# A change to a kernel

A Trainium2 kernel in raw Bass. Each change is traced through the code before it is run; then its result is given, and at the end why.

## The inputs

From the reference program:

~~~python
kernel_name = 'mk_xattn_ffn_d2_seqx_r8_b9f777'
~~~

The reference program's inputs, by name, type and shape:

~~~text
x: float32 [4, 256, 128]
ctx_1024: float32 [4, 256, 128]
L0_xattn_w_cq: float32 [128]
L0_xattn_b_cq: float32 []
L0_xattn_w_c: float32 [128]
L0_xattn_b_c: float32 []
L0_xattn_w_q: float32 [128]
L0_xattn_b_q: float32 []
L0_xattn_W_l: float32 [128, 512]
L0_xattn_b_l: float32 [128]
L0_ffn_Wg: float32 [128, 8]
L0_ffn_W1: float32 [8, 128, 256]
L0_ffn_W2: float32 [8, 128, 256]
L0_ffn_W3: float32 [8, 256, 128]
L1_xattn_W_q: float32 [128, 128]
L1_xattn_W_k: float32 [128, 128]
L1_xattn_W_v: float32 [128, 128]
L1_xattn_W_o: float32 [128, 128]
L1_xattn_b_o: float32 [128]
L1_ffn_kernel: bfloat16 [128, 128]
L1_ffn_input_scale: float32 [1]
L1_ffn_kernel_scale: float32 [1]
L1_ffn_bias: bfloat16 [128]
~~~

## The kernel

This version passes the check below. Parts that the changes do not touch are left out, as marked.

~~~python
import concourse.bass as bass
from concourse import mybir
from contextlib import ExitStack
P = 128
BATCH, SEQ = 4, 256
TOK = BATCH * SEQ
NT = TOK // P
TPB = SEQ // P
HALF = TOK // 2
TPH = NT // 2
E, HID = 8, 256
HB = HID // P
HALVES = ((0, TPH), (TPH, NT))
CHUNKS = ((0, TPH), (TPH, NT - TPB), (NT - TPB, NT))
UNITS = 2 * E
HEADS, HD = 16, 8
HPG = 4
G = HEADS // HPG
QUAD = 32
SHIFT_ROW = 24
# ... lines 21 to 23 left out
C_AQ, C_AK, C_ONE, C_IOTA, C_ID = 0, 1, 2, 3, 3 + E
C_ZERO = C_IOTA
N_CONST = C_ID + P
S_WCQ, S_WQ, S_WC, S_B, S_SIN, S_SK, N_SMALL = 0, 1, 2, 3, 6, 7, 8
def build(nc, x_d, ctx_d, ctxT_d, small_d, const_d, wl_d, bl_d, wg_d, w12_d, w3_d,
          wq_d, wk_d, wv_d, wo_d, bo_d, fk_d, fb_d, rw_d, out_d):
    fp32, r32 = mybir.dt.float32, mybir.dt.float32r
# ... lines 31 to 36 left out
    with stack:
        def sb(name, shape, dt=fp32):
            return stack.enter_context(nc.sbuf_tensor(name, shape, dt))
        def sem(name):
            return stack.enter_context(nc.semaphore(name))
        def plain(ap):
            return ap.bitcast(fp32)
        const = sb("const", [P, N_CONST])
        small = sb("small", [P, N_SMALL])
        ident = const[:, C_ID:C_ID + P]
# ... lines 47 to 50 left out
        wg = sb("wg", [P, E])
        wgs = sb("wgs", [P, 2, E], r32)
        raw = sb("raw", [P, E * 2 * HID + E * HB * P])
        w12raw = raw[:, 0:E * 2 * HID].rearrange("p (e c) -> p e c", e=E)
        w3raw = raw[:, E * 2 * HID:].rearrange("p (e c) -> p e c", e=E)
# ... lines 56 to 62 stand in the diff
        wo = sb("wo", [P, P])
        bo = sb("bo", [1, P])
        ones = sb("ones", [1, P])
# ... lines 66 to 69 left out
        xT = sb("xT", [P, 2, TOK], r32)
# ... lines 71 to 94 left out
        logit = sb("logit", [P, NT, E])
        top = sb("top", [P, NT, 8])
        topi = sb("topi", [P, NT, 8], u32)
        topf = sb("topf", [P, NT, 2])
        gap = sb("gap", [P, 4, NT])
        route = sb("route", [P, 3, NT, E])
# ... lines 101 to 107 stand in the diff
        tanhs = att_flat[:, 0:TOK].rearrange("p (k t) -> p k t", k=HB)
        gated = att_flat[:, TOK:2 * TOK].rearrange("p (k t) -> p k t", k=HB)
        hid = attT[:, 0:2, :, :].rearrange("p a b c -> p a (b c)")
        hids = sb("hids", [P, 2, 2, HB, HALF], r32)
        vall = sb("vall", [P, NT, P])
        vones = sb("vones", [P, TPB, HEADS, QUAD])
        wx_flat = wx[:, :, :, :].rearrange("p e s c -> p (e s c)")
        km = wx_flat[:, 0:G * HPG * SEQ].rearrange("p (g h k) -> p g h k", g=G, h=HPG)
# ... lines 116 to 142 left out
        pair = [stack.enter_context(nc.psum_tensor(f"banks{i}{i + 1}", [P, 1024], fp32)) for i in (3, 5)]
        bk = [lone[i] if i in lone else pair[(i - 3) // 2][:, 512 * ((i - 3) % 2):512 * ((i - 3) % 2 + 1)]
              for i in range(8)]
        names = """
          ld_x ld_ctx ld_par ld_w ld_att stored setup ident16_s v_zero km_zero w12_hi w12_lo w3_hi w3_lo ctx_hi
          ctx_lo wqk_hi wqk_lo wg_hi wg_lo v_ps v_ev bl_added st1 ag1 ve1 rs1 ln1 st2 ag2 ve2 rs2 ln2 st3 ag3
# ... lines 149 to 160 stand in the diff
            sp.dma_start(xs[:, :, :], x_d).then_inc(S["ld_x"], 16)
            sp.dma_start(ctxT[:, :], ctxT_d).then_inc(S["ld_ctx"], 16)
            sp.dma_start(ctx[:, :, :], ctx_d).then_inc(S["ld_ctx"], 16)
# ... lines 164 to 200 stand in the diff
                else:
                    sp.wait_ge(S["out_s"], c // 2 + 1)
                sp.dma_start(out_d[:, slice(*span), :], res[:, slice(*span), :]).then_inc(S["stored"], 16)
            sp.wait_ge(S["stored"], 16 * len(CHUNKS))
        @block.gpsimd
        def _(pool):
# ... lines 207 to 212 left out
            def inverse_deviation(n, part, span):
                tiles = slice(*span)
                pool.wait_ge(S[f"ag{n}"], span[1])
                pool.tensor_scalar(vpe[:, tiles], mv[:, tiles, 1], EPS, None, ALU.add).then_inc(S[f"ve{n}"], 1)
                pool.wait_ge(S[f"ve{n}"], part + 1)
                pool.tensor_tensor(rstd[:, tiles], vpe[:, tiles], expo[:, tiles], ALU.pow).then_inc(S[f"rs{n}"], 1)
                pool.wait_ge(S[f"rs{n}"], part + 1)
# ... lines 220 to 222 left out
            def w12_lo(*experts):
                for e in experts:
                    pool.wait_ge(S["w12_hi"], e + 1)
                    pool.tensor_tensor(w12[:, e, 1, :], w12raw[:, e, :], plain(w12[:, e, 0, :]), ALU.subtract)\
                        .then_inc(S["w12_lo"], 1)
# ... lines 228 to 232 left out
            for e in range(0, E, 2):
                pool.wait_ge(S["w3_hi"], e // 2 + 1)
                pool.tensor_tensor(w3[:, e:e + 2, 1, :], w3raw[:, e:e + 2, :], plain(w3[:, e:e + 2, 0, :]),
                                   ALU.subtract).then_inc(S["w3_lo"], 1)
            pool.wait_ge(S["ctx_hi"], 1)
            pool.tensor_tensor(ctxTs[:, 1, :], ctxT[:, :], plain(ctxTs[:, 0, :]), ALU.subtract)\
                .then_inc(S["ctx_lo"], 1)
            def hidden_lo(n, p, first):
                for k in range(HB):
                    pool.wait_ge(S["hid_hi"], HB * n + k + 1)
                    if not first:
# ... lines 244 to 270 stand in the diff
                pool.wait_ge(S["v_ev"], 2)
                src = vall[:, TPB * b:TPB * (b + 1), :] if isinstance(b, int) else vall[:, bass.ds(TPB * b, TPB), :]
                pool.tensor_copy(vones[:, :, :, 0:HD], src.rearrange("p t (h d) -> p t h d", h=HEADS))\
                    .then_inc(S["v_s"], 1)
                pool.wait_ge(S["v_s"], b + 1)
            def masked_keys(m, g, first):
                pool.wait_ge(S["ks_s"], m + 1)
                if not first:
                    pool.wait_ge(S["s2_ps"], 2 * (m - 3))
                for j in range(2, HPG):
                    rows = slice(QUAD * j, QUAD * (j + 1))
                    pool.tensor_tensor(km[rows, g, j, :], ks[rows, g % 2, :],
                                       const[rows, C_ZERO:C_ZERO + 1].broadcast_to([QUAD, SEQ]), ALU.add)\
                        .then_inc(S["km_pool"], 1)
                    pool.wait_ge(S["km_pool"], 2 * m + j - 1)
            def pool_batch(b, first, last):
                for g in range(G):
                    if g == 1 and not first:
# ... lines 289 to 299 stand in the diff
                pool_batch(b, False, False)
            pool_batch(BATCH - 1, False, True)
            inverse_deviation(4, 0, CHUNKS[0])
            inverse_deviation(4, 1, CHUNKS[1])
            cols = slice(0, CHUNKS[0][1] * P)
            pool.wait_ge(S["f_s"], 4)
            pool.tensor_tensor(fq[:, cols], fv[:, cols], fe[:, cols], ALU.add).then_inc(S["r_pool"], 1)
            inverse_deviation(4, 2, CHUNKS[2])
            pool.wait_ge(S["r_pool"], 1)
            pool.tensor_tensor(fq[:, cols], fq[:, cols], fe[:, cols], ALU.subtract).then_inc(S["q_pool"], 1)
            cols, tiles, n = slice(CHUNKS[1][0] * P, CHUNKS[1][1] * P), slice(*CHUNKS[1]), CHUNKS[1][1] - CHUNKS[1][0]
            pool.wait_ge(S["y_s"], 2)
            pool.tensor_tensor(yz[:, cols].rearrange("p (t d) -> p t d", t=n),
                               yb[:, cols].rearrange("p (t d) -> p t d", t=n),
                               fb[:, :].unsqueeze(1).broadcast_to([P, n, P]), ALU.add).then_inc(S["yz_pool"], 1)
            pool.wait_ge(S["yz_pool"], 1)
            pool.tensor_tensor(res[:, tiles, :], xs[:, tiles, :], yz[:, cols].rearrange("p (t d) -> p t d", t=n),
                               ALU.add).then_inc(S["out_pool"], 1)
        @block.scalar
        def _(act):
            act.dma_start(const[:, :], const_d).then_inc(S["ld_par"], 16)
# ... lines 321 to 323 left out
            for dst, src in ((wqkraw[:, 0, :], wq_d), (wqkraw[:, 1, :], wk_d), (wv[:, :], wv_d),
                             (wo[:, :], wo_d), (bo[:, :], bo_d), (fk[:, :], fk_d), (fb[:, :], fb_d)):
                act.dma_start(dst, src).then_inc(S["ld_att"], 16)
            act.wait_ge(S["ld_par"], 80)
            act.copy(ident16[:, :], ident).then_inc(S["ident16_s"], 1)
            for h in range(2):
# ... lines 330 to 333 left out
                act.copy(cT[:, cols], bk[h][:, :]).then_inc(S["cT_ev"], 1)
            def w12_hi(*experts):
                act.wait_ge(S["ld_w"], 32)
                for e in experts:
                    act.copy(w12[:, e, 0, :], w12raw[:, e, :]).then_inc(S["w12_hi"], 1)
            def row_exp(b):
                act.wait_ge(S["row_max"], b // 2 + 1)
                c0 = (b % 2) * SEQ
# ... lines 342 to 346 left out
            for t in range(NT):
                act.wait_ge(S["s_max"], t // TPB + 1)
                c0 = (t % TPB) * SEQ
# ... lines 350 to 363 left out
            def query_context(h):
                act.wait_ge(S["c2q_ps"], h + 1)
                act.copy(c2qT[:, h * HALF:(h + 1) * HALF], bk[h][:, :]).then_inc(S["c2q_ev"], 1)
            query_context(0)
            act.wait_ge(S["bcol_ps"], 1)
            act.copy(bcol[:, :], bk[7][:, 16:16 + NT]).then_inc(S["bcol_ev"], 1)
# ... lines 370 to 375 left out
            act.copy(q2c[:, :], bk[7][:, 32:32 + BATCH]).then_inc(S["q2c_ev"], 1)
            w12_hi(5, 6, 7)
            for e in range(0, E, 2):
                act.copy(w3[:, e:e + 2, 0, :], w3raw[:, e:e + 2, :]).then_inc(S["w3_hi"], 1)
            for h in range(2):
                act.wait_ge(S["v_ps"], h + 1)
                act.copy(vall[:, h * TPH:(h + 1) * TPH, :], bk[6 + h][:, :]).then_inc(S["v_ev"], 1)
            act.copy(ctxTs[:, 0, :], ctxT[:, :]).then_inc(S["ctx_hi"], 1)
            for h in range(2):
                act.wait_ge(S["xT_ps"], h + 1)
                act.copy(xT[:, 0, h * HALF:(h + 1) * HALF], bk[4 + h][:, :]).then_inc(S["xT_hi"], 1)
            def gates(n, first):
                for k in range(HB):
                    act.wait_ge(S["uv_ps"], HB * n + k + 1)
                    if not first:
                        act.wait_ge(S["gate_s"], HB * (n - 1) + k + 1)
                    act.activation(tanhs[:, k, :], bk[2 * k][:, :], ACT.Tanh, scale=0.5).then_inc(S["tanh_s"], 1)
            def hidden_hi(n, p, early):
                for k in range(HB):
                    act.wait_ge(S["hid_s"], HB * n + k + 1)
                    if not early:
                        act.wait_ge(S["y_ps"], n - 1)
                    act.copy(hids[:, p, 0, k, :], hid[:, k, :]).then_inc(S["hid_hi"], 1)
            gates(0, True)
            for h in range(2):
                act.wait_ge(S["logitT_ps"], h + 1)
                act.copy(logitT[:, h * HALF:(h + 1) * HALF], bk[4 + 3 * h][0:E, :]).then_inc(S["logitT_ev"], 1)
            hidden_hi(0, 0, True)
            act.copy(wqk[:, 0, :, :], wqkraw[:, :, :]).then_inc(S["wqk_hi"], 1)
            act.wait_ge(S["gap_s"], 1)
            act.activation(gap[:, 1, :], gap[:, 0, :], ACT.Exp).then_inc(S["gap_exp"], 1)
            gates(1, False)
            for h in range(2):
# ... lines 409 to 425 stand in the diff
                act.copy(hiQ.bitcast(r32), bk[0][:, 0:SEQ]).then_inc(S["q_hi"], 1)
            def keys_hi(m):
                if not (isinstance(m, int) and m == 0):
                    act.wait_ge(S["ks_s"], m)
                act.activation(hiK.bitcast(r32), bk[0][:, SEQ:2 * SEQ], ACT.Identity,
                               bias=const[:, C_ONE:C_ONE + 1]).then_inc(S["k_hi"], 1)
            def proj_hi(m):
                act.wait_ge(S["proj_ps"], m + 1)
                queries_hi(m)
                keys_hi(m)
            def masked_keys(m, g, first):
                act.wait_ge(S["ks_s"], m + 1)
                if not first:
                    act.wait_ge(S["s2_ps"], 2 * (m - 3))
                for j in range(2):
                    rows = slice(QUAD * j, QUAD * (j + 1))
                    ins = act.copy(km[rows, g, j, :], ks[rows, g % 2, :])
                ins.then_inc(S["km_act"], 1)
# ... lines 444 to 449 left out
            def o_copy(m, g, bank=7):
                act.wait_ge(S["pv_ps"], m + 1)
                act.copy(os_[:, g, :], bk[bank][:, SEQ:2 * SEQ]).then_inc(S["o_ev"], 1)
            def act_batch(b, first, last):
                for g in range(G):
                    m = G * b + g
                    ahead = not (last and g >= 2)
                    if not first or g >= 2:
                        o_copy(m - 2, (g - 2) % G)
# ... lines 459 to 487 stand in the diff
                act_batch(b, False, False)
            act_batch(BATCH - 1, False, True)
            def chunk_norm(c):
# ... lines 491 to 508 left out
            def chunk_turned(c):
# ... lines 510 to 512 left out
                act.copy(xqT[:, cols], bk[c][:, 0:n].bitcast(bf16)).then_inc(S["fT_ev"], 1)
# ... lines 514 to 522 left out
            act.copy(aoT[:, :], bk[7][:, 0:SEQ]).then_inc(S["aoT_ev"], 1)
# ... lines 524 to 534 left out
        def _(dve):
# ... lines 536 to 544 left out
            def scaled(n, part, span, out=xn):
                dve.wait_ge(S[f"ag{n}"], span[1])
                dve.wait_ge(S[f"rs{n}"], part + 1)
                for t in range(*span):
                    dve.tensor_scalar(out[:, t, :], xs[:, t, :], mv[:, t, 0:1], rstd[:, t:t + 1],
                                      ALU.subtract, ALU.mult).then_inc(S[f"ln{n}"], 1)
# ... lines 551 to 637 left out
            def routing():
                dve.wait_ge(S["logit_ps"], 1)
                dve.tensor_copy(logit[:, :, :], bk[7][:, 0:NT * E].rearrange("p (t e) -> p t e", t=NT))\
                    .then_inc(S["logit_ev"], 1)
                dve.wait_ge(S["logit_ev"], 1)
                for t in range(NT):
                    dve.max(top[:, t, :], logit[:, t, :]).then_inc(S["top_s"], 1)
                for t in range(NT):
                    dve.wait_ge(S["top_s"], t + 1)
                    dve.max_index(topi[:, t, :], top[:, t, :], logit[:, t, :]).then_inc(S["topi_s"], 1)
                dve.wait_ge(S["top_s"], NT)
                dve.tensor_tensor(gap[:, 0, :], top[:, :, 1], top[:, :, 0], ALU.subtract).then_inc(S["gap_s"], 1)
                dve.wait_ge(S["topi_s"], NT)
                dve.tensor_copy(topf[:, :, :], topi[:, :, 0:2]).then_inc(S["route_s"], 1)
                dve.wait_ge(S["gap_exp"], 1)
                dve.tensor_scalar(gap[:, 2, :], gap[:, 1, :], 1.0, 2.0, ALU.add, ALU.mult).then_inc(S["route_s"], 1)
                dve.wait_ge(S["route_s"], 2)
                dve.reciprocal(gap[:, 2, :], gap[:, 2, :]).then_inc(S["route_s"], 1)
                dve.wait_ge(S["route_s"], 3)
                dve.tensor_tensor(gap[:, 3, :], gap[:, 1, :], gap[:, 2, :], ALU.mult).then_inc(S["route_s"], 1)
                iota = const[:, C_IOTA:C_IOTA + E].unsqueeze(1).broadcast_to([P, NT, E])
                for r in range(2):
                    dve.wait_ge(S["route_s"], 4)
                    dve.tensor_tensor(route[:, r, :, :], iota, topf[:, :, r:r + 1].broadcast_to([P, NT, E]),
                                      ALU.is_equal).then_inc(S["route_s"], 1)
                for r in range(2):
                    dve.wait_ge(S["route_s"], 5 + r)
                    dve.tensor_tensor(route[:, r, :, :], route[:, r, :, :],
                                      gap[:, 2 + r, :].unsqueeze(2).broadcast_to([P, NT, E]), ALU.mult)\
                        .then_inc(S["route_s"], 1)
                dve.wait_ge(S["route_s"], 8)
                dve.tensor_tensor(rw[:, :, :], route[:, 0, :, :], route[:, 1, :, :], ALU.add).then_inc(S["route_s"], 1)
            def hidden(n, first):
                for k in range(HB):
                    dve.wait_ge(S["tanh_s"], HB * n + k + 1)
                    if not first:
                        dve.wait_ge(S["hid_s"], HB * (n - 1) + k + 1)
                    dve.scalar_tensor_tensor(gated[:, k, :], tanhs[:, k, :], 1.0, bk[2 * k][:, :],
                                             ALU.add, ALU.mult).then_inc(S["gate_s"], 1)
                    dve.wait_ge(S["gate_s"], HB * n + k + 1)
                    if not first:
# ... lines 679 to 703 stand in the diff
                dve.tensor_tensor(xs[:, tiles, :], xs[:, tiles, :],
                                  bk[6 + h][:, :].rearrange("p (t d) -> p t d", t=TPH), ALU.add)\
# ... lines 706 to 715 stand in the diff
                dve.wait_ge(S["k_hi"], m + 1)
                if not first:
                    dve.wait_ge(S["s1_ps"], 4 * (m - 3))
                    dve.wait_ge(S["qa_s"], m - 3)
                dve.scalar_tensor_tensor(qs[:, g, :], hiQ, const[:, C_AQ:C_AQ + 1],
                                         bk[0][:, 0:SEQ], ALU.mult, ALU.add).then_inc(S["qs_s"], 1)
            def stack_keys(m, g, first):
                dve.wait_ge(S["k_hi"], m + 1)
                if not first or g >= 2:
                    dve.wait_ge(S["km_act"], m - 1)
                    dve.wait_ge(S["km_pool"], 2 * (m - 1))
                dve.scalar_tensor_tensor(ks[:, g % 2, :], hiK, const[:, C_AK:C_AK + 1],
                                         bk[0][:, SEQ:2 * SEQ], ALU.mult, ALU.add).then_inc(S["ks_s"], 1)
            def maxima(m, g, pieces, first):
                for r in pieces:
                    dve.wait_ge(S["s1_ps"], 4 * m + r + 1)
                    if not first:
                        dve.wait_ge(S["mT_ps"], m - 1)
                    c0 = SHIFT_ROW + 2 * QUAD * (r % 2)
                    dve.tensor_reduce(negm[:, g % 2, r // 2, c0:c0 + QUAD + 1:QUAD],
                                      bk[1 + r % 2][:, :].rearrange("p (h k) -> p h k", h=2),
                                      AX.X, ALU.max, negate=True).then_inc(S["s1_max"], 1)
            def shifted(m, g, first):
# ... lines 739 to 742 left out
                dve.tensor_tensor(qa[:, g, :], bk[2][:, 0:SEQ], plain(qs[:, g, :]), ALU.add).then_inc(S["qa_s"], 1)
            def normalise(b, t):
# ... lines 745 to 747 left out
                dve.reciprocal(den[:, t, :, :].unsqueeze(3), heads[:, :, :, HD:HD + 1]).then_inc(S["den_s"], 1)
                dve.wait_ge(S["den_s"], 2 * b + t + 1)
                dve.tensor_tensor(ao[:, t, :].rearrange("p (g h d) -> p g h d", g=G, h=HPG),
                                  heads[:, :, :, 0:HD], den[:, t, :, :].unsqueeze(3).broadcast_to([P, G, HPG, HD]),
                                  ALU.mult).then_inc(S["ao_s"], 1)
            def add_attention(b, tiles):
                dve.wait_ge(S["wo_ps"], b + 1)
                dve.tensor_tensor(xs[:, tiles, :], xs[:, tiles, :],
                                  bk[7][:, 0:SEQ].rearrange("p (t d) -> p t d", t=TPB), ALU.add)\
                    .then_inc(S["x3_s"], 1)
            def dve_batch(b, first, last):
                for g in range(G):
                    m = G * b + g
                    more = not (last and g == G - 1)
                    ahead = not (last and g >= 2)
# ... lines 763 to 768 stand in the diff
                    if more:
                        maxima(m + 1, (g + 1) % G, (1, 2), first and g == 0)
                    if g == 1 and not first:
                        normalise(b - 1, 0)
                    if more:
                        maxima(m + 1, (g + 1) % G, (3,), first and g == 0)
                    if g == 1 and not first:
                        normalise(b - 1, 1)
# ... lines 777 to 800 stand in the diff
            dve_batch(BATCH - 1, False, True)
            def chunk_out(c):
                cols = slice(CHUNKS[c][0] * P, CHUNKS[c][1] * P)
                tiles = slice(*CHUNKS[c])
                n = CHUNKS[c][1] - CHUNKS[c][0]
                dve.wait_ge(S["y_s"], c + 1)
                dve.tensor_tensor(yz[:, cols].rearrange("p (t d) -> p t d", t=n),
                                  yb[:, cols].rearrange("p (t d) -> p t d", t=n),
                                  fb[:, :].unsqueeze(1).broadcast_to([P, n, P]), ALU.add).then_inc(S["yz_s"], 1)
                dve.wait_ge(S["yz_s"], c // 2 + 1)
                dve.tensor_tensor(res[:, tiles, :], xs[:, tiles, :], yz[:, cols].rearrange("p (t d) -> p t d", t=n),
                                  ALU.add).then_inc(S["out_s"], 1)
# ... lines 813 to 846 left out
        def _(pe):
            def three(out, w, x, start, stop):
                pe.matmul(out, w[0], x[0], start=start, stop=False)
                pe.matmul(out, w[0], x[1], start=False, stop=False)
                return pe.matmul(out, w[1], x[0], start=False, stop=stop)
            def turn(ln, out, bank, h):
                for t in range(TPH):
                    pe.wait_ge(S[ln], h * TPH + t + 1)
                    ins = pe.transpose(bk[bank][:, t * P:(t + 1) * P], xn[:, h * TPH + t, :], ident)
                ins.then_inc(S[out], 1)
# ... lines 857 to 943 left out
            def logits():
                pe.wait_ge(S["wg_lo"], 1)
                for h in range(2):
                    cols = slice(h * HALF, (h + 1) * HALF)
                    ins = three(bk[4 + 3 * h][0:E, :], (wgs[:, 0, :], wgs[:, 1, :]), (xT[:, 0, cols], xT[:, 1, cols]),
                                True, True)
                    ins.then_inc(S["logitT_ps"], 1)
            def logits_turned():
                pe.wait_ge(S["logitT_ev"], 2)
                for tile in range(NT):
# ... lines 954 to 1011 stand in the diff
                    pe.wait_ge(S["qs_s"], m)
                if late is not None:
                    pe.wait_ge(S["ao_s"], late)
                cols = slice(b * SEQ, (b + 1) * SEQ) if isinstance(b, int) else bass.ds(SEQ * b, SEQ)
                src = (xT, ctxTs)[a]
                ins = three(bk[0][:, a * SEQ:(a + 1) * SEQ],
                            (wqk[:, 0, a, g * P:(g + 1) * P], wqk[:, 1, a, g * P:(g + 1) * P]),
                            (src[:, 0, cols], src[:, 1, cols]), True, True)
                if a == 1 and early:
                    ins.then_inc(S["early_ps"], 1)
                elif a == 1 or early:
                    ins.then_inc(S["proj_ps"], 1)
            def scores(m, g, r, first):
# ... lines 1025 to 1033 left out
                t, pair = r // 2, r % 2
# ... lines 1035 to 1078 left out
                ins.then_inc(S["wo_ps"], 1)
            def pe_batch(b, first, last):
                for g in range(G):
# ... lines 1082 to 1087 stand in the diff
                        scores(m + 1, (g + 1) % G, 1, False)
                        scores(m + 1, (g + 1) % G, 2, False)
                    if g == 1 and not first:
                        pe.wait_ge(S["o_ev"], G * b)
                        pe.wait_ge(S["ks_s"], m + 3)
# ... lines 1093 to 1107 left out
                    if not (last and g >= 1):
                        project(m + 3, (g + 3) % G, b + (g + 3) // G, 0, TPB * b - 1 if g == 1 and not first else None)
                    if not (last and g >= 2):
                        scores(m + 2, (g + 2) % G, 0, False)
                    if not (last and g >= 1):
                        project(m + 3, (g + 3) % G, b + (g + 3) // G, 1)
                    if g == 1 and not first:
                        pe.wait_ge(S["ao_s"], TPB * b)
                    if g == 2 and not first:
# ... lines 1117 to 1146 stand in the diff
                pe_batch(b, False, False)
            pe_batch(BATCH - 1, False, True)
            outputs(G * BATCH - 1, G - 1, BATCH - 1, False, 2)
# ... lines 1150 to 1155 left out
            def chunk_turn(c):
                pe.wait_ge(S["xq_s"], c + 2)
                for t in range(*CHUNKS[c]):
                    c0 = (t - CHUNKS[c][0]) * P // 2
# ... lines 1160 to 1162 left out
            def chunk_product(c):
                pe.wait_ge(S["fT_ev"], c + 1)
                for t in range(*CHUNKS[c]):
                    c0 = (t - CHUNKS[c][0]) * P
# ... lines 1167 to 1173 left out
def kernel(**inputs):
# ... lines 1175 to 1187 left out
    const = np.zeros((P, N_CONST), np.float32)
# ... lines 1189 to 1212 left out
    routing = nc.dram_tensor("routing", (E, TOK), mybir.dt.float32, kind="Internal").ap()
# ... lines 1214 to 1216 left out
~~~

## The check

Each version is built for the chip and then run in the instruction-level simulator with its race detector on. The run must end, and the outputs must be finite and agree with the reference within bounds. A version can fail by a data race, a semaphore race, a deadlock, NaN or inf, wrong values, a read of memory that it has not written, or a refusal by the build. The simulator fills memory that was never written with NaN and refuses most reads of bytes that still belong to an earlier tile. The race detector takes semaphore waits and drains, with what follows from them, as order. Queue order serves between TensorE's matmuls and transposes, except in the row-tile case below; on another engine it does not order a compute instruction's write after an earlier compute instruction's read, whatever the distance. It also counts as data races, when nothing orders them, two engines on one PSUM bank and 32-partition quadrant, reads included; two matmuls from different row tiles of one tiling mode into one bank and quadrant; and two Pool instructions in which different Q7 cores both read or both write the same 16 partitions, the cores being counted from each operand's start partition. A wait on an engine's compute instruction covers its earlier compute instructions. Most reads of SBUF or PSUM bytes last written under another tensor's name are refused, padding included.

## Change 1, to the kernel above

~~~diff
--- before.py
+++ after.py
@@ -56,7 +56,6 @@
         WX = 2 * HID + HB * P
         wx = sb("wx", [P, E, 2, WX], r32)
         w12, w3 = wx[:, :, :, 0:2 * HID], wx[:, :, :, 2 * HID:WX]
-        wxs = sb("wxs", [P, 2, 2, WX], r32)
         wqkraw = sb("wqkraw", [P, 2, G * P])
         wqk = sb("wqk", [P, 2, 2, G * P], r32)
         wv = sb("wv", [P, P])
@@ -101,7 +100,7 @@
         rw = sb("rw", [P, NT, E])
         rwT = sb("rwT", [E, TOK])
         logitT = rwT
-        rwb = sb("rwb", [P, 2, TOK])
+        rwb = sb("rwb", [P, E, HALF])
         accT = cpT
         yw = ccT[:, :].rearrange("p (u t) -> p u t", u=2)
         att_flat = att[:, :, :].rearrange("p t q -> p (t q)")
@@ -149,12 +148,14 @@
           ve3 rs3 ln3 st4 ag4 ve4 rs4 ln4 ln4_act cT_ps cT_ev cpT_ev cw_ps s_ps s_max s_exp s_rinv s_norm aT_ps
           aT_ev c2q_ps c2q_ev cc_ev bsum_s cv_s row_ps row_max row_exp row_inv bcol_ps bcol_ev q2c_ps q2c_ev
           w14_s z_ps z_add xT_ps xT_hi xT_lo logitT_ps logitT_ev logit_ps logit_ev top_s topi_s gap_s gap_exp
-          route_s w12_in0 w12_in1 w3_in0 w3_in1 rwT_ps rwT_ev rw_out rwb0 rwb1 uv_ps tanh_s gate_s hid_s hid_hi
+          route_s rwT_ps rwT_ev rw_out rwb00 rwb01 rwb02 rwb03 rwb10 rwb11 rwb12 rwb13 uv_ps tanh_s gate_s hid_s hid_hi
           hid_lo y_ps y_w y_acc accT_ps moe_s x3T_ps x3T_hi x3T_lo early_ps proj_ps q_hi k_hi qs_s ks_s km_act
           km_pool s1_ps s1_max mT_ps qa_s s2_ps p_s v_s pv_ps o_ev oT_ps den_s ao_s aoT_ps aoT_ev wo_ps x3_s
           rs_s kv_s kovf_s fv_s q_s ovf_s f_s r_s r_pool q_pool nmr_s yz_pool out_pool xq_s fT_ps fT_ev f_ps y_s
           yz_s out_s""".split()
         S = {n: sem(n) for n in names}
+        def added(n):
+            return n - n // E
         block = stack.enter_context(nc.Block())
         @block.sync
         def _(sp):
@@ -164,37 +165,17 @@
             sp.dma_start(wl[:, :, :], wl_d).then_inc(S["ld_par"], 16)
             sp.dma_start(w12raw, w12_d).then_inc(S["ld_w"], 16)
             sp.dma_start(w3raw, w3_d).then_inc(S["ld_w"], 16)
-            def stage(e, parity, what, used):
-                if used:
-                    sp.wait_ge(S[used[0]], used[1])
-                c0, c1 = (0, 2 * HID) if what == "w12" else (2 * HID, WX)
-                src = wx[:, e:e + 1, :, c0:c1] if isinstance(e, int) else wx[:, bass.ds(e, 1), :, c0:c1]
-                sp.dma_start(plain(wxs[:, parity:parity + 1, :, c0:c1]), plain(src))\
-                    .then_inc(S[f"{what}_in{parity}"], 16)
-            def spread(e, parity, reused):
-                if reused:
-                    sp.wait_ge(S["y_w"], 2 * (e - 1))
-                src = rw_d[e:e + 1, :] if isinstance(e, int) else rw_d[bass.ds(e, 1), :]
-                sp.dma_start(rwb[:, parity, :], src.broadcast_to([P, TOK])).then_inc(S[f"rwb{parity}"], 16)
-            sp.wait_ge(S["w12_lo"], 2)
-            for parity in range(2):
-                stage(parity, parity, "w12", None)
-            sp.wait_ge(S["w3_lo"], 1)
-            for parity in range(2):
-                stage(parity, parity, "w3", None)
+            def spread(h, q):
+                src = rw_d[2 * q:2 * q + 2, h * HALF:(h + 1) * HALF].unsqueeze(0).broadcast_to([P, 2, HALF])
+                sp.dma_start(rwb[:, 2 * q:2 * q + 2, :], src).then_inc(S[f"rwb{h}{q}"], 16)
             sp.wait_ge(S["rwT_ev"], 2)
             sp.dma_start(rw_d, rwT[:, :]).then_inc(S["rw_out"], 16)
             sp.wait_ge(S["rw_out"], 16)
-            spread(0, 0, False)
-            spread(1, 1, False)
-            sp.wait_ge(S["w12_lo"], E)
-            sp.wait_ge(S["w3_lo"], E // 2)
-            with sp.Fori(1, E // 2) as i:
-                for parity in range(2):
-                    e = 2 * i + parity
-                    stage(e, parity, "w12", ("uv_ps", 2 * HB * (e - 1)))
-                    spread(e, parity, True)
-                    stage(e, parity, "w3", ("y_ps", 2 * (e - 1)))
+            for q in range(E // 2):
+                spread(0, q)
+            for q in range(E // 2):
+                sp.wait_ge(S["y_w"], 2 * q + 2)
+                spread(1, q)
             for c, span in enumerate(CHUNKS):
                 if c == 1:
                     sp.wait_ge(S["out_pool"], 1)
@@ -244,27 +225,25 @@
                         pool.wait_ge(S["y_ps"], n - 1)
                     pool.tensor_tensor(hids[:, p, 1, k, :], hid[:, k, :], plain(hids[:, p, 0, k, :]),
                                        ALU.subtract).then_inc(S["hid_lo"], 1)
-            def accumulate(n, p, first):
+            def accumulate(n):
                 pool.wait_ge(S["y_w"], n + 1)
-                cols = slice(p * HALF, (p + 1) * HALF)
-                if first:
-                    pool.tensor_copy(accT[:, cols], yw[:, p, :]).then_inc(S["y_acc"], 1)
-                else:
-                    pool.wait_ge(S["y_acc"], n - 1)
-                    pool.tensor_tensor(accT[:, cols], accT[:, cols], yw[:, p, :], ALU.add)\
-                        .then_inc(S["y_acc"], 1)
+                h = n // E
+                if n % E > 1:
+                    pool.wait_ge(S["y_acc"], added(n) - 1)
+                cols = slice(h * HALF, (h + 1) * HALF)
+                pool.tensor_tensor(accT[:, cols], accT[:, cols], yw[:, n % 2, :], ALU.add).then_inc(S["y_acc"], 1)
             hidden_lo(0, 0, True)
             pool.wait_ge(S["wqk_hi"], 1)
             pool.tensor_tensor(wqk[:, 1, :, :], wqkraw[:, :, :], plain(wqk[:, 0, :, :]), ALU.subtract)\
                 .then_inc(S["wqk_lo"], 1)
-            for n in range(1, 4):
-                hidden_lo(n, n % 2, n < 2)
-            for n in range(2):
-                accumulate(n, n, True)
-            with pool.Fori(1, UNITS // 4) as i:
-                for j in range(4):
-                    hidden_lo(4 * i + j, j % 2, False)
-                    accumulate(4 * i + j - 2, j % 2, False)
+            hidden_lo(1, 1, True)
+            for n in range(2, UNITS):
+                hidden_lo(n, n % 2, False)
+                if (n - 2) % E:
+                    accumulate(n - 2)
+                if n == UNITS - 3:
+                    inverse_deviation(3, 0, HALVES[0])
+            accumulate(UNITS - 2)
             def values(b, first):
                 if not first:
                     pool.wait_ge(S["pv_ps"], G * b)
@@ -289,11 +268,11 @@
                         values(b, False)
                     if not (last and g >= 2):
                         masked_keys(G * b + g + 2, (g + 2) % G, first and g < 2)
-            inverse_deviation(3, 0, HALVES[0])
-            pool.wait_ge(S["km_zero"], 1)
-            for m in range(2):
-                masked_keys(m, m, True)
+            pool.wait_ge(S["y_acc"], added(UNITS - 2))
+            pool.wait_ge(S["km_zero"], G)
+            masked_keys(0, 0, True)
             inverse_deviation(3, 1, HALVES[1])
+            masked_keys(1, 1, True)
             values(0, True)
             pool_batch(0, True, False)
             with pool.Fori(1, BATCH - 1) as b:
@@ -409,17 +388,17 @@
                 act.wait_ge(S["rwT_ps"], h + 1)
                 act.copy(rwT[:, h * HALF:(h + 1) * HALF], bk[4 + h][0:E, :]).then_inc(S["rwT_ev"], 1)
             hidden_hi(1, 1, True)
-            gates(2, False)
-            hidden_hi(2, 0, False)
-            gates(3, False)
-            hidden_hi(3, 1, False)
-            with act.Fori(1, UNITS // 4) as i:
-                for j in range(4):
-                    gates(4 * i + j, False)
-                    hidden_hi(4 * i + j, j % 2, False)
+            for n in range(2, UNITS):
+                gates(n, False)
+                hidden_hi(n, n % 2, False)
+                if n >= UNITS - G:
+                    g = n - (UNITS - G)
+                    act.wait_ge(S["y_ps"], UNITS - G - 1)
+                    act.copy(wx_flat[:, g * HPG * SEQ:(g + 1) * HPG * SEQ],
+                             const[:, C_ZERO:C_ZERO + 1].broadcast_to([P, HPG * SEQ])).then_inc(S["km_zero"], 1)
             def norm_hi(h):
                 act.wait_ge(S["x3T_ps"], h + 1)
-                act.copy(xT[:, 0, h * HALF:(h + 1) * HALF], bk[3 + h][:, :]).then_inc(S["x3T_hi"], 1)
+                act.copy(xT[:, 0, h * HALF:(h + 1) * HALF], bk[6 + h][:, :]).then_inc(S["x3T_hi"], 1)
             def queries_hi(m):
                 if not (isinstance(m, int) and m == 0):
                     act.wait_ge(S["qs_s"], m)
@@ -459,29 +438,23 @@
                     if ahead:
                         masked_keys(m + 2, (g + 2) % G, first and g < 2)
                     exps(m, g, 0, first and g < 2)
+                    if g == 1 and first:
+                        norm_hi(1)
                     if g == 2 and not first:
                         act.wait_ge(S["aoT_ps"], b)
                         act.copy(aoT[:, :], bk[7][:, 0:SEQ]).then_inc(S["aoT_ev"], 1)
                     if not (last and g >= 1):
                         proj_hi(m + 3)
                     exps(m, g, 1, first and g < 2)
-            for parity in range(2):
-                act.wait_ge(S[f"w12_in{parity}"], 16 * E // 2)
-                act.wait_ge(S[f"w3_in{parity}"], 16 * E // 2)
-            act.copy(wx_flat[:, 0:G * HPG * SEQ], const[:, C_ZERO:C_ZERO + 1].broadcast_to([P, G * HPG * SEQ]))\
-                .then_inc(S["km_zero"], 1)
-            act.wait_ge(S["km_zero"], 1)
+            norm_hi(0)
             act.wait_ge(S["early_ps"], 1)
             keys_hi(0)
+            act.wait_ge(S["proj_ps"], 1)
+            queries_hi(0)
+            act.wait_ge(S["km_zero"], G)
             masked_keys(0, 0, True)
-            act.wait_ge(S["early_ps"], 2)
-            keys_hi(1)
-            norm_hi(0)
+            proj_hi(1)
             masked_keys(1, 1, True)
-            for m in range(2):
-                act.wait_ge(S["proj_ps"], m + 1)
-                queries_hi(m)
-            norm_hi(1)
             proj_hi(2)
             act_batch(0, True, False)
             with act.Fori(1, BATCH - 1) as b:
@@ -679,25 +652,17 @@
                         dve.wait_ge(S["hid_lo"], HB * (n - 1) + k + 1)
                     dve.tensor_tensor(hid[:, k, :], gated[:, k, :], bk[2 * k + 1][:, :], ALU.mult)\
                         .then_inc(S["hid_s"], 1)
-            def weigh(n, parity, pair, h, first):
+            def weigh(n):
+                h, e = n // E, n % E
                 dve.wait_ge(S["y_ps"], n + 1)
-                cols = slice(h * HALF, (h + 1) * HALF)
-                dve.wait_ge(S[f"rwb{parity}"], 16 * pair + 16)
-                if not first:
-                    dve.wait_ge(S["y_acc"], n - 1)
-                dve.tensor_tensor(yw[:, h, :], bk[4 + h][:, :], rwb[:, parity, cols], ALU.mult)\
-                    .then_inc(S["y_w"], 1)
-            hidden(0, True)
-            routing()
-            hidden(1, False)
-            hidden(2, False)
-            hidden(3, False)
-            for n in range(2):
-                weigh(n, 0, 0, n, True)
-            with dve.Fori(1, UNITS // 4) as i:
-                for j in range(4):
-                    hidden(4 * i + j, False)
-                    weigh(4 * i + j - 2, 1 - j // 2, i - 1 + j // 2, j % 2, False)
+                dve.wait_ge(S[f"rwb{h}{e // 2}"], 16)
+                if e == 0:
+                    out = accT[:, h * HALF:(h + 1) * HALF]
+                else:
+                    out = yw[:, n % 2, :]
+                    if n > 2:
+                        dve.wait_ge(S["y_acc"], added(n - 2))
+                dve.tensor_tensor(out, bk[4 + n % 2][:, :], rwb[:, e, :], ALU.mult).then_inc(S["y_w"], 1)
             def add_experts(h):
                 tiles = slice(h * TPH, (h + 1) * TPH)
                 dve.wait_ge(S["accT_ps"], h + 1)
@@ -706,10 +671,22 @@
                     .then_inc(S["moe_s"], 1)
             def sum_moments(h):
                 moments(3, HALVES[h], lambda t: dve.wait_ge(S["moe_s"], h + 1))
+            hidden(0, True)
+            routing()
+            hidden(1, False)
+            for n in range(2, UNITS):
+                hidden(n, False)
+                weigh(n - 2)
+                if n == UNITS - 4:
+                    add_experts(0)
+                if n == UNITS - 3:
+                    sum_moments(0)
+                if n == UNITS - 2:
+                    scaled(3, 0, HALVES[0])
             def norm_lo(h):
                 cols = slice(h * HALF, (h + 1) * HALF)
                 dve.wait_ge(S["x3T_hi"], h + 1)
-                dve.tensor_tensor(xT[:, 1, cols], bk[3 + h][:, :], plain(xT[:, 0, cols]), ALU.subtract)\
+                dve.tensor_tensor(xT[:, 1, cols], bk[6 + h][:, :], plain(xT[:, 0, cols]), ALU.subtract)\
                     .then_inc(S["x3T_lo"], 1)
             def stack_queries(m, g, first):
                 dve.wait_ge(S["q_hi"], m + 1)
@@ -763,6 +740,10 @@
                     if more:
                         maxima(m + 1, (g + 1) % G, (0,), first and g == 0)
                     shifted(m, g, first)
+                    if g == 0 and first:
+                        scaled(3, 1, HALVES[1])
+                    if g == 2 and first:
+                        norm_lo(1)
                     if ahead:
                         stack_queries(m + 2, (g + 2) % G, first and g < 2)
                         stack_keys(m + 2, (g + 2) % G, first and g < 2)
@@ -777,24 +758,19 @@
                     if g == 3 and not first:
                         tiles = bass.ds(TPB * (b - 1), TPB) if not last else slice(TPB * (b - 1), TPB * b)
                         add_attention(b - 1, tiles)
-            weigh(UNITS - 2, 1, E // 2 - 1, 0, False)
-            add_experts(0)
-            sum_moments(0)
-            weigh(UNITS - 1, 1, E // 2 - 1, 1, False)
+            norm_lo(0)
+            weigh(UNITS - 2)
+            stack_keys(0, 0, True)
+            weigh(UNITS - 1)
+            stack_queries(0, 0, True)
             dve.wait_ge(S["setup"], 1)
-            dve.wait_ge(S["km_zero"], 1)
-            stack_keys(0, 0, True)
-            scaled(3, 0, HALVES[0])
+            maxima(0, 0, range(1), True)
             add_experts(1)
+            maxima(0, 0, range(1, 2), True)
+            stack_queries(1, 1, True)
             stack_keys(1, 1, True)
-            norm_lo(0)
             sum_moments(1)
-            stack_queries(0, 0, True)
-            maxima(0, 0, range(2), True)
-            scaled(3, 1, HALVES[1])
-            stack_queries(1, 1, True)
             maxima(0, 0, range(2, 4), True)
-            norm_lo(1)
             dve_batch(0, True, False)
             with dve.Fori(1, BATCH - 1) as b:
                 dve_batch(b, False, False)
@@ -954,58 +930,62 @@
                     ins = pe.transpose(bk[7][:, tile * E:(tile + 1) * E], logitT[:, tile * P:(tile + 1) * P],
                                        ident[0:E, 0:E])
                 ins.then_inc(S["logit_ps"], 1)
-            def up(n, pair, parity, h, first, blocks=range(HB)):
-                if h == 0:
-                    pe.wait_ge(S[f"w12_in{parity}"], 16 * pair + 16)
+            def up(n, blocks=range(HB)):
+                h, e = n // E, n % E
+                pe.wait_ge(S["w12_lo"], e + 1)
                 cols = slice(h * HALF, (h + 1) * HALF)
                 x = (xT[:, 0, cols], xT[:, 1, cols])
                 for k in blocks:
                     for w, used in enumerate(("gate_s", "hid_s")):
-                        if not first:
+                        if n > 0:
                             pe.wait_ge(S[used], HB * (n - 1) + k + 1)
                         c0 = w * HID + k * P
-                        ins = three(bk[2 * k + w][:, :], (wxs[:, parity, 0, c0:c0 + P], wxs[:, parity, 1, c0:c0 + P]),
+                        ins = three(bk[2 * k + w][:, :], (w12[:, e, 0, c0:c0 + P], w12[:, e, 1, c0:c0 + P]),
                                     x, True, True)
                     ins.then_inc(S["uv_ps"], 1)
-            def down(n, pair, parity, h, first):
-                pe.wait_ge(S[f"w3_in{parity}"], 16 * pair + 16)
+            def down(n):
+                e, p = n % E, n % 2
+                pe.wait_ge(S["w3_lo"], e // 2 + 1)
                 pe.wait_ge(S["hid_lo"], HB * (n + 1))
-                if not first:
+                if n > 1:
                     pe.wait_ge(S["y_w"], n - 1)
                 for k in range(HB):
-                    c0 = 2 * HID + k * P
-                    ins = three(bk[4 + h][:, :], (wxs[:, parity, 0, c0:c0 + P], wxs[:, parity, 1, c0:c0 + P]),
-                                (hids[:, h, 0, k, :], hids[:, h, 1, k, :]), k == 0, k == HB - 1)
+                    ins = three(bk[4 + p][:, :], (w3[:, e, 0, k * P:(k + 1) * P], w3[:, e, 1, k * P:(k + 1) * P]),
+                                (hids[:, p, 0, k, :], hids[:, p, 1, k, :]), k == 0, k == HB - 1)
                 ins.then_inc(S["y_ps"], 1)
+            def first_half_turned():
+                pe.wait_ge(S["y_acc"], added(E - 1))
+                for t in range(TPH):
+                    ins = pe.transpose(bk[6][:, t * P:(t + 1) * P], accT[:, t * P:(t + 1) * P], ident)
+                ins.then_inc(S["accT_ps"], 1)
+            def second_half_turned():
+                pe.wait_ge(S["y_acc"], added(UNITS - 2))
+                pe.wait_ge(S["y_w"], UNITS)
+                for t in range(TPH):
+                    out = bk[7][:, t * P:(t + 1) * P]
+                    pe.matmul(out, accT[:, HALF + t * P:HALF + (t + 1) * P], ident, start=True, stop=False)
+                    ins = pe.matmul(out, yw[:, 1, t * P:(t + 1) * P], ident, start=False, stop=True)
+                ins.then_inc(S["accT_ps"], 1)
             pe.wait_ge(S["xT_lo"], 1)
-            up(0, 0, 0, 0, True)
+            up(0)
             pe.wait_ge(S["xT_lo"], 2)
             pe.wait_ge(S["v_ev"], 2)
             logits()
-            up(1, 0, 0, 1, False, (0,))
+            up(1, (0,))
             logits_turned()
-            up(1, 0, 0, 1, False, (1,))
+            up(1, (1,))
             pe.wait_ge(S["route_s"], 9)
             for h in range(2):
                 for t in range(TPH):
                     ins = pe.transpose(bk[4 + h][0:E, t * P:(t + 1) * P], rw[:, h * TPH + t, :], ident)
                 ins.then_inc(S["rwT_ps"], 1)
-            for n in range(2, 4):
-                up(n, 0, 1, n % 2, False)
-                pe.wait_ge(S["rwT_ev"], 2)
-                down(n - 2, 0, 0, n % 2, True)
-            with pe.Fori(1, UNITS // 4) as i:
-                for j in range(4):
-                    up(4 * i + j, i, j // 2, j % 2, False)
-                    down(4 * i + j - 2, i - 1 + j // 2, 1 - j // 2, j % 2, False)
-            def sum_turned(h):
-                pe.wait_ge(S["y_acc"], UNITS - 3 + h)
-                pe.wait_ge(S["y_w"], UNITS - 1 + h)
-                for t in range(TPH):
-                    out = bk[6 + h][:, t * P:(t + 1) * P]
-                    pe.matmul(out, accT[:, h * HALF + t * P:h * HALF + (t + 1) * P], ident, start=True, stop=False)
-                    ins = pe.matmul(out, yw[:, h, t * P:(t + 1) * P], ident, start=False, stop=True)
-                ins.then_inc(S["accT_ps"], 1)
+            for n in range(2, UNITS):
+                up(n)
+                if n == 2:
+                    pe.wait_ge(S["rwT_ev"], 2)
+                down(n - 2)
+                if n == UNITS - 5:
+                    first_half_turned()
             def project(m, g, b, a, late=None, early=False):
                 if a == 0 and not early:
                     pe.wait_ge(S["ks_s"], m)
@@ -1082,6 +1062,10 @@
                     m = G * b + g
                     more = not (last and g == G - 1)
                     turn_maxima(m, g)
+                    if first and g == 1:
+                        turn("ln3", "x3T_ps", 7, 1)
+                    if first and g == 2:
+                        pe.wait_ge(S["x3T_lo"], 2)
                     if not first or g >= 2:
                         outputs(m - 2, (g - 2) % G, b if g >= 2 else b - 1, first and g == 2)
                     if more:
@@ -1117,30 +1101,26 @@
                         pe.wait_ge(S["aoT_ev"], b)
                     if g == 3 and not first:
                         pe.wait_ge(S["x3_s"], b)
-            down(UNITS - 2, E // 2 - 1, 1, 0, False)
-            pe.wait_ge(S["gate_s"], HB * UNITS - 1)
+            turn("ln3", "x3T_ps", 6, 0)
+            down(UNITS - 2)
             pe.wait_ge(S["ctx_lo"], 1)
             pe.wait_ge(S["wqk_lo"], 1)
+            pe.wait_ge(S["gate_s"], HB * UNITS - 1)
             project(0, 0, 0, 1, early=True)
-            sum_turned(0)
-            down(UNITS - 1, E // 2 - 1, 1, 1, False)
-            sum_turned(1)
+            down(UNITS - 1)
+            pe.wait_ge(S["x3T_lo"], 1)
             pe.wait_ge(S["ks_s"], 1)
-            project(1, 1, 0, 1, early=True)
-            turn("ln3", "x3T_ps", 3, 0)
-            pe.wait_ge(S["x3T_lo"], 1)
-            pe.wait_ge(S["ks_s"], 2)
             project(0, 0, 0, 0, early=True)
+            second_half_turned()
             for r in range(2):
                 scores(0, 0, r, True)
-            project(1, 1, 0, 0, early=True)
+            for a in range(2):
+                project(1, 1, 0, a)
             for r in range(2, 4):
                 scores(0, 0, r, True)
-            turn("ln3", "x3T_ps", 4, 1)
             for a in range(2):
                 project(2, 2, 0, a)
             scores(1, 1, 0, False)
-            pe.wait_ge(S["x3T_lo"], 2)
             pe.wait_ge(S["setup"], 1)
             pe_batch(0, True, False)
             with pe.Fori(1, BATCH - 1) as b:
~~~

### Trace

1. Hunks in order.
- `wxs` is removed; `rwb` becomes `[P, E, HALF]`.
- Semaphores `rwb00`..`rwb13` replace `w12_in*`, `w3_in*`, `rwb0/1`; `added(n)` is new.
- SP: staging is gone; `spread(h, q)` fills two rows of `rwb`.
- Pool: `accumulate(n)` is unrolled; `inverse_deviation(3, 0)` moves into the loop; the prologue waits `km_zero >= G`.
- ACT: `km` is zeroed in four pieces; `norm_hi` reads banks 6 and 7; `norm_hi(1)` moves into batch 0.
- DVE: `weigh(n)` is half-major; half-0 norm work moves into the loop; `scaled(3, 1)` and `norm_lo(1)` move into batch 0.
- PE: `up`/`down` read `wx` directly; two turn functions; `turn` into banks 6 and 7; projections reordered.

2. Space. `wxs` frees 2·2·768·4 = 12288 bytes; `rwb` grows from 8192 to 16384. The total shrinks, and semaphores rise by two.

3. Weights. `up(n)` waits `w12_lo >= e + 1`, `down(n)` waits `w3_lo >= e // 2 + 1`; each lo write follows its hi write on Pool's own wait. The calls of `w12_lo` are left out; the printed `w12_hi(5, 6, 7)` ascends. Unit n uses half n//8, expert n%8 and `hids` parity n%2 on ACT, Pool and PE alike.

4. Can zeroing `km` destroy weights still needed? An expert holds 2·768 = 1536 elements. Pieces g = 0..3 cover elements 0..4095, which is experts 0, 1 and part of 2 (3072..4607). Their last readers are units 8, 9, 10. `act.wait_ge(S["y_ps"], UNITS - G - 1)` is 11, raised by `down(10)`; that wait covers `up(10)` and everything earlier on PE. Units 11..15 read experts 3..7, from element 4608. ACT and Pool both wait `km_zero >= 4` before `masked_keys(0, 0)`. DVE lost its `km_zero` wait, but `stack_keys(0)` waits `k_hi >= 1`, an ACT instruction later than all four copies.

5. `rwb`. Each DMA has its own semaphore, waited at 16. `spread(1, q)` overwrites rows 2q and 2q+1 after `y_w >= 2q + 2`, which `weigh(2q + 1)` raises: q=0 needs 2, q=3 needs 8. `weigh(8)` needs `rwb10`, issued after `weigh(1)`. The repeat is on the source side, which the Trainium skill, "DMA: Bandwidth & Descriptors", permits.

6. `y_acc` counts. Pool accumulates units 1..7 (counts 1..7) and 9..14 (counts 8..13), equal to `added(n)`.
- Units 0 and 8 are written straight into `accT` by `weigh`; `accumulate(1)` and `accumulate(9)` wait `y_w >= 2` and 10, covering them.
- `accumulate(2)` waits `y_acc >= 1`, `accumulate(10)` waits 8, `accumulate(14)` waits 12: each its predecessor.
- `yw` reuse: `weigh(3)` waits 1 (unit 1 read); `weigh(9)` waits 7; `weigh(10)` waits 7, and slot 0 was last read at count 6; `weigh(15)` waits 12 (unit 13). `weigh(1)` and `weigh(2)` are first uses by the experts, after `y_ps`.
- `second_half_turned` waits 13 and `y_w >= 16`, then adds `yw[:, 1]`, unit 15. All eight experts reach each half.

7. Banks 4 and 5. `down(n)` waits `y_w >= n - 1`, the read of the same bank by `weigh(n - 2)`; `down(0)` follows `rwT_ev >= 2`. The final read of bank 5 is covered by `y_w >= 16` before any score matmul.

8. Bank 6. PE waited `v_ev >= 2` before `logits()`. `first_half_turned` runs after `down(9)` and waits `y_acc >= 7`; `accumulate(7)` needs `hidden_lo(9)` and `weigh(7)`, neither behind it. `add_experts(0)` reads on `accT_ps >= 1`. `turn("ln3", ..., 6, 0)` waits `ln3`, raised by `scaled`, a later DVE instruction. ACT then reads, DVE reads after `x3T_hi >= 1`, and PE waits `x3T_lo >= 1` before attention. The three engines alternate by semaphore.

9. Bank 7. The routing read is covered by `route_s >= 9`. `second_half_turned` closes each two-matmul group before the next `start=True`, so cleared bits harm nothing. `add_experts(1)` reads; `scaled(3, 1)` later raises `ln3` to 5..8; the turn at g=1 waits on those. At g=2, `pe.wait_ge(S["x3T_lo"], 2)` precedes the first `outputs`, whose result `o_copy` reads from bank 7. The bodies of `outputs` and `turn_maxima` are left out; `shifted` reads bank 2.

10. Bank 0. `project(0, a=1, early)` waits `gate_s >= 31`, the DVE read for unit 15, k=0, which follows the tanh. It raises `early_ps` to 1; `keys_hi(0)` reads; `stack_keys(0)` reads after `k_hi >= 1`; PE waits `ks_s >= 1`, writes queries and raises `proj_ps` to 1. `queries_hi(0)` and `stack_queries(0)` follow in chain. `project(1, a=0)` waits `ks_s >= 1` and `qs_s >= 1`; a=1 raises `proj_ps` to 2, matching `proj_hi(1)`. `stack_queries(1)` waits `q_hi` and `k_hi` at 2. The count for m=2 is 3, as `m + 1` asks.

11. `xT`. `norm_hi(0)` overwrites half 0 after `x3T_ps >= 1`, later on PE than `up(7)`. Half 1 is overwritten after `x3T_ps >= 2`, later than `up(15)`. Projections before g=2 of batch 0 use b=0 or 1, columns below 512; b=2 comes after `x3T_lo >= 2`.

12. A cycle in the expert tail? DVE: `sum_moments(0)` at n=13 gives `ag3` = 4; Pool, after `hidden_lo(13)` and `accumulate(11)`, gives `rs3` = 1; `scaled` at n=14 proceeds. `hidden(14)` needs only `hid_lo` of unit 13. `norm_lo(0)` needs ACT past `hidden_hi(15)` (`hid_s` 32, `y_ps` 14) and the PE turn, which needs `ln3` = 4. `down(14)` and `down(15)` need `y_w` 13 and 14, raised inside the loop. Every wait points backward.

13. A cycle in batch 0? Pool's `inverse_deviation(3, 1)` needs `ag3` = 8 from `sum_moments(1)`, which sits behind `stack_keys(1)` and needs only `project(1)`; `masked_keys(1)` follows, then `scores(1, 1, 1)`. `scaled(3, 1)` at g=0 precedes the PE turn at g=1. `norm_hi(1)` follows `masked_keys(3)` and `exps(1, 1, 0)`, fed by PE at g=1. `norm_lo(1)` follows `maxima(3, r=0)`, scored at PE g=1, and `shifted(2)`, fed by `turn_maxima(2)`, issued before the `x3T_lo` wait. No loop closes.

14. Pool neighbours. `masked_keys` uses rows from 64; `pool.wait_ge(S["y_acc"], 13)` drains earlier Pool work first, and both `masked_keys` and `inverse_deviation` end in a wait on themselves.

15. The storage of `xn`, `ks`, `qs`, `hiQ` and `hiK` is left out, so aliasing against the moved writes is not decided here.

16. Weighing. No printed line shows an unordered access, a miscount or a cycle. The riskiest new access is the zeroing of `wx_flat` while experts still run, closed by `act.wait_ge(S["y_ps"], UNITS - G - 1)`; next is the reuse of bank 7, closed by `pe.wait_ge(S["x3T_lo"], 2)`. The residual risk is a race through an unprinted alias. The version is expected to pass.

Verdict before the run: it passes the check (chance of passing: 80 in 100).

### Result

The version passed the check. It also gave the right result on a Trainium2 chip.

## Why change 1 passed

A near version failed with a data race:

~~~text
RaceCondition: Serialization hazard (Pool instruction with Q7 core 4 reading SBUF partitions 64-79 then Pool instruction with Q7 core 0 reading SBUF partitions 64-79): the earlier instruction is Pool instruction #79 and engine Pool is only synchronized with Pool instructions through #78 when the current instruction issues; two Q7 cores both reading, or both writing, the same 16 SBUF partitions at the same time can corrupt data and hang the Pool engine (seen on trn2 hardware). Make the Pool engine wait for the earlier instruction's completion before it issues the current one.
Earlier instruction:
[cut]
~~~

From that version to this one:

~~~diff
--- before.py
+++ after.py
@@ -269,4 +269,5 @@
                     if not (last and g >= 2):
                         masked_keys(G * b + g + 2, (g + 2) % G, first and g < 2)
+            pool.wait_ge(S["y_acc"], added(UNITS - 2))
             pool.wait_ge(S["km_zero"], G)
             masked_keys(0, 0, True)
~~~

The tightest place is the Pool hand-over from the experts to attention. `accumulate(UNITS - 2)` reads `accT` and `yw` on all 128 partitions. The next Pool instruction, in `masked_keys(0, 0, True)`, reads `ks[rows, g % 2, :]` from partition 64. The deciding rule comes from the check and the message: two Pool instructions in which different Q7 cores read the same 16 partitions need a wait, with cores counted from the operand's start partition. So core 4 and then core 0 read partitions 64-79.

`pool.wait_ge(S["y_acc"], added(UNITS - 2))` waits for 14 − 1 = 13, the increment of `accumulate(14)` itself. The near version lacks it. Its latest Pool cover is the wait for 12 inside `accumulate(14)`, one instruction short, matching "through #78" against #79; the added line waits for exactly that instruction and the fault is gone, so the pair is these two. The `km_zero` and `ks_s` waits do not reach count 13. Before the change, `inverse_deviation(3, 0, HALVES[0])` stood here and ended in a wait on its own `rs3`; the change moved it into the loop.

The Trainium skill, "GPSIMD Engine Reference", agrees that consecutive Pool instructions are no barrier. The near version on a chip: not run.

The trace in hindsight. The forecast was right. Step 14 decided it by naming the `y_acc` wait at 13 before rows 64, though step 16 ranked other accesses as riskier. Two "only" claims are false. Step 12, "`hidden(14)` needs only `hid_lo` of unit 13": it also waits `tanh_s` (29, 30), `hid_s` (27, 28) and `gate_s` (29, 30). Step 13, `sum_moments(1)` "needs only `project(1)`": it waits `moe_s >= 2`, from `add_experts(1)` after `second_half_turned`. Neither forms a cycle. Steps 3, 9 and 15 rested on left-out lines (the `w12_lo` calls, `outputs`, `turn_maxima`, storage of `xn`, `ks`, `qs`); the pass settles that the race detector found no unordered access there.

To carry over. When a change moves a Pool block that ended in a wait on its own semaphore, check the Pool instructions that become neighbours. If one starts at partition 0 and the next at another partition, look for a wait whose count reaches the earlier instruction's own increment.
